# A change to a kernel

A Trainium2 kernel in Tile for eight cores. Each change is traced through the code before it is run; then its result is given, and at the end why.

## The inputs

From the reference program:

~~~python
kernel_name = 'mk_adaln_d1_jaxref_r4_ea2fef'
~~~

The reference program's inputs, by name, type and shape, before any split over the cores:

~~~text
L0_attn_x: bfloat16 [8, 512, 256]
L0_attn_ln_gamma: bfloat16 [256]
L0_attn_ln_beta: bfloat16 [256]
L0_attn_W_in: bfloat16 [1024, 256]
L0_attn_conv_w: bfloat16 [512, 1, 4]
L0_attn_conv_b: bfloat16 [512]
L0_attn_W_out: bfloat16 [256, 512]
L0_attn_A: bfloat16 [16, 16]
L0_attn_Bm: bfloat16 [16, 512]
L0_attn_Cm: bfloat16 [16, 512]
L0_ffn_w1: bfloat16 [8, 256, 1024]
L0_ffn_b1: bfloat16 [8, 1024]
L0_ffn_w2: bfloat16 [8, 1024, 256]
L0_ffn_b2: bfloat16 [8, 256]
L0_ffn_wr: bfloat16 [256, 8]
L0_ffn_br: bfloat16 [8]
L0_c: bfloat16 [8, 256]
L0_wmod: bfloat16 [256, 1536]
~~~

## The kernel

This version passes the check below. Parts that the changes do not touch are left out, as marked.

~~~python
import concourse.bass as bass
import concourse.tile as tile
from concourse import mybir
from concourse.libnrt import PhysicalAddress, get_dma_mask_from_physical, logical_to_physical_core_id
from concourse.kernels.custom_comms.operand import DstId, remote_transfer
BF = mybir.dt.bfloat16
FH = mybir.dt.float16
F32 = mybir.dt.float32
I32 = mybir.dt.int32
U32 = mybir.dt.uint32
ET = mybir.EngineType
OP = mybir.AluOpType
AF = mybir.ActivationFunctionType
AX = mybir.AxisListType
EPS = 1e-5
KEEP = set("""b1 erow slr x2 xh fin ident identh onesH iota_h pcol gsb mT c1T gT gb2 vals slot P gate ds4 b1T pcol_i vec ot_0 ot_1""".split()) | {
    f"w{m}_{e}" for m in (1, 2) for e in range(8)}
BLK = (0, 1, 4, 5)
CORES = ("core_a", "core_b", "hbm")
def input_shard_spec():
    return {
        "L0_attn_x": (CORES, None, None),
        "L0_c": (CORES, None),
    }
def kernel(tc, ins, outs):
# ... lines 26 to 30 left out
    with ExitStack() as ctx:
        cp = ctx.enter_context(tc.tile_pool(name="cp", bufs=1))
        every = cp.tile([128, 4, 8, 256], BF, name="every")
        actx = ExitStack()
        cur = {"p": cp}
        def T(name, shape, dt=F32):
            return (cp if name in KEEP else cur["p"]).tile(shape, dt, name=name)
        cur["p"] = actx.enter_context(tc.tile_pool(name="ap", bufs=1))
        wp = actx.enter_context(tc.tile_pool(name="wp", bufs=2))
# ... lines 40 to 45 left out
        wmod = T("wmod", [128, 2, 1536], BF)
        wmod_v = wmod_d[:, :].rearrange("(k p) n -> p k n", p=128)
        nc.sync.dma_start(out=wmod[:, :, 0:512], in_=wmod_v[:, :, 0:512])
        win = T("win", [128, 8, 256], BF)
        win_v = win_d[:, :].rearrange("(h p q) d -> p h q d", h=2, p=128)
# ... lines 51 to 53 left out
        nc.sync.dma_start(out=bm[:], in_=ins["L0_attn_Bm"][:, :])
        nc.sync.dma_start(out=wmod[:, :, 512:1536], in_=wmod_v[:, :, 512:1536])
        wout = T("wout", [128, 2, 512], BF)
        nc.sync.dma_start(out=wout[:], in_=wout_d[:, :].rearrange("(k p) i -> p k i", p=128))
        a_nat = T("a_nat", [16, 16], BF)
        convw = T("convw", [128, 4, 4], BF)
# ... lines 60 to 62 left out
        nc.sync.dma_start(out=vrow[0:16, :], in_=ins["L0_ffn_b2"][:, :].rearrange("e (k d) -> (e k) d", k=2))
        wr = T("wr", [128, 2, 8], BF)
        nc.sync.dma_start(out=wr[:], in_=ins["L0_ffn_wr"][:, :].rearrange("(k p) e -> p k e", p=128))
        cm = T("cm", [128, 512], BF)
        convb_h = T("convb_h", [128, 4], BF)
# ... lines 68 to 73 left out
        man = ctx.enter_context(tc.manual_schedule(engines={ET.PE, ET.DVE, ET.Activation, ET.Pool}))
        onesb = T("onesb", [128, 128], BF)
        nc.vector.memset(onesb[:], 1.0)
        onesf = T("onesf", [128, 128])
        nc.vector.memset(onesf[:], 1.0)
# ... lines 79 to 81 left out
        nc.scalar.activation(warm[:], onesf[0:1, 0:8], AF.Silu)
        ident = T("ident", [128, 128], BF)
        nc.gpsimd.affine_select(out=ident[:], in_=onesb[:], pattern=[[-1, 128]], compare_op=OP.is_equal,
                                fill=0.0, base=0, channel_multiplier=1)
        nc.gpsimd.dma_start(out=a_nat[:], in_=ins["L0_attn_A"][:, :])
        nc.gpsimd.dma_start(out=convw[:], in_=ins["L0_attn_conv_w"][:, :, :].rearrange("(p q) o k -> p q (o k)", p=128))
        sel = T("sel", [128, 128], BF)
        nc.gpsimd.affine_select(out=sel[:], in_=onesb[:], pattern=[[1, 128]], compare_op=OP.is_equal,
                                fill=0.0, base=-112, channel_multiplier=-1)
        pw_all = T("pw", [128, 9, 32])
# ... lines 92 to 101 left out
        mrow_b, m8row_b = T("mrow_b", [128, 144], BF), T("m8row_b", [128, 128], BF)
        br = T("br", [128, 8], BF)
        m64row_b = T("m64row_b", [128, 112], BF)
        for t_ in (pw_all[:], br[:], cm[:], mrow[:], m8row[:], m64row[:]):
            nc.vector.memset(t_, 0.0)
        for r_ in (mrow, m8row, m64row):
            nc.vector.tensor_copy(r_[0:16, 0:16], ident[0:16, 0:16])
        nc.gpsimd.dma_start(out=cm[0:16, :], in_=ins["L0_attn_Cm"][:, :])
        nc.gpsimd.dma_start(out=br[0:1, :], in_=ins["L0_ffn_br"][:].rearrange("(o e) -> o e", o=1))
        for t_ in (btl[:], state[:], hcar[:], mrow_b[:], m8row_b[:], m64row_b[:], xp[:, :, 0:3], c3[:], zbt[:, :, 0:112], z2[:, 0:112]):
            nc.vector.memset(t_, 0.0)
# ... lines 113 to 120 left out
        def rstd_of(var, name, between=()):
            between = list(between)
            def gap():
                if between:
                    between.pop(0)()
            n = var.shape[-1]
            ve, yi, t, r = T(name + "v", [128, n]), T(name + "i", [128, n], I32), T(name + "t", [128, n]), T(name, [128, n])
            nc.vector.tensor_scalar_add(ve[:], var, EPS)
# ... lines 129 to 134 left out
            nc.vector.scalar_tensor_tensor(out=t[:], in0=t[:], scalar=0.6122585141758884, in1=ve[:], op0=OP.mult, op1=OP.mult)
            gap()
            nc.vector.scalar_tensor_tensor(out=t[:], in0=t[:], scalar=-2.0429872213244833, in1=t[:], op0=OP.add, op1=OP.mult)
            gap()
            nc.vector.scalar_tensor_tensor(out=r[:], in0=t[:], scalar=1.8759771596373278, in1=y, op0=OP.add, op1=OP.mult)
            while between:
                gap()
            return r
        def stats(dst, src):
            st = wp.tile([128, 6], F32, name="bnst", bufs=4)
            nc.vector.bn_stats(out=st[:], in_=src)
            return lambda: nc.vector.bn_aggr(out=dst, in_=st[:])
        def gatefix(out, g, name):
            sg, ab = T(name + "s", list(g.shape)), T(name + "a", list(g.shape))
            nc.vector.tensor_scalar(out=sg[:], in0=g, scalar1=0.0, scalar2=2.0, op0=OP.is_ge, op1=OP.mult)
            nc.vector.scalar_tensor_tensor(out=ab[:], in0=g, scalar=-1.0, in1=g, op0=OP.mult, op1=OP.max)
            nc.vector.tensor_scalar_max(ab[:], ab[:], 0.25)
            nc.vector.scalar_tensor_tensor(out=out, in0=sg[:], scalar=-1.0, in1=ab[:], op0=OP.add, op1=OP.mult)
        with tc.tile_pool(name="pa", bufs=1, space=bass.MemoryType.PSUM) as pa:
            def MM():
                return pa.tile([128, 512], F32, name="mm", bufs=8)
            def TR():
                return MM()[:].bitcast(BF)[:, 0:512]
            def SM():
                return MM()[:, 0:128]
            wps = MM()
            def spin(n, after=None):
                if after is not None:
                    nc.tensor.matmul(wps[0:4, 0:4], after, after, start=True, stop=True)
                for _ in range(n):
                    nc.tensor.matmul(wps[:], ident[:], ident[:].unsqueeze(1).broadcast_to([128, 4, 128]), start=True, stop=True)
            S = T("S", [128, 2, 128], BF)
            Sf = T("Sf", [128, 2])
            Sc = T("Sc", [128, 2, 2], BF)
            def power(k):
                ps = SM()
                nc.tensor.matmul(ps[0:16, 0:16], pw[k - 1][:, 16:32], pw[k - 1][:, 0:16], start=True, stop=True)
                nc.tensor.matmul(ps[0:16, 16:32], pw[k - 1][:, 0:16], pw[k - 1][:, 16:32], start=True, stop=True)
                nc.scalar.copy(pw[k][0:16, :], ps[0:16, 0:32])
            def modmm(o, c0, w, start=True):
                for k in range(2):
                    nc.tensor.matmul(o, S[:, k, :], wmod[:, k, c0:c0 + w], start=(start and k == 0), stop=(k == 1))
            def row(r, k, have, take):
                ps = SM()
                nc.tensor.matmul(ps[0:16, 0:take * 16], pw[k][:, 0:16], r[:, 0:take * 16], start=True, stop=True)
                return lambda: nc.scalar.copy(r[0:16, have * 16:(have + take) * 16], ps[0:16, 0:take * 16])
            winT = T("winT", [128, 2, 8, 128], BF)
            def wint(hh, k):
                ps = TR()
                for q in range(4):
                    nc.tensor.transpose(ps[:, q * 128:(q + 1) * 128], win[:, hh * 4 + q, k * 128:(k + 1) * 128], ident[:])
                return lambda: nc.scalar.copy(winT[:, k, hh * 4:hh * 4 + 4, :].rearrange("p q n -> p (q n)"), ps[:])
            xT = T("xT", [128, 2, 512], BF)
            def xtr(k):
                ps = TR()
                for j in range(4):
                    nc.tensor.transpose(ps[:, j * 128:(j + 1) * 128], x[:, j, k * 128:(k + 1) * 128], ident[:])
                return lambda: nc.scalar.copy(xT[:, k, :], ps[:])
            mv1, mv2, mv3 = T("mv1", [128, 4, 2]), T("mv2", [128, 4, 2]), T("mv3", [128, 4, 2])
            sa, ca1, ga = modbc[:, 0, :], modbc[:, 1, :], modbc[:, 2, :]
            diag = T("diag", [128, 4, 128], BF)
            convwf = T("convwf", [128, 16])
            def mkdiag(lo, hi):
                for i in range(lo, hi):
                    nc.gpsimd.tensor_scalar(out=diag[:, i, :], in0=ident[:], scalar1=convwf[:, i:i + 1], scalar2=None, op0=OP.mult)
            spin(3)
            psca, pssa = MM(), MM()
            psc_ = MM()
            for k in range(2):
                nc.tensor.matmul(psc_[:, k * 128:(k + 1) * 128], c_row[0:1, k * 128:(k + 1) * 128], onesb[0:1, 0:128],
                                 start=True, stop=True)
            psA = TR()
            nc.tensor.transpose(psA[0:16, 0:16], a_nat[:], ident[0:16, 0:16])
            nc.tensor.matmul(psca[:, 0:256], o128[:], onesb[:].unsqueeze(1).broadcast_to([128, 2, 128]), start=True, stop=False)
            nc.scalar.activation(S[:], psc_[:, 0:256].rearrange("p (k n) -> p k n", k=2), AF.Silu)
            nc.scalar.copy(pw[0][0:16, 0:16], a_nat[:])
            nc.scalar.copy(pw[0][0:16, 16:32], psA[0:16, 0:16])
            nc.scalar.activation(Sf[:], psc_[:, 0:256:128], AF.Silu)
            nc.gpsimd.tensor_copy(Sc[:, :, 0], Sf[:])
            nc.gpsimd.tensor_sub(Sc[:, :, 1], Sf[:], Sc[:, :, 0])
            nc.gpsimd.tensor_copy(convwf[:], convw[:].rearrange("p q k -> p (q k)"))
            mkdiag(0, 4)
            spin(1)
            modmm(psca[:, 0:256], 256, 256, start=False)
            power(1)
            nc.scalar.copy(ca1, psca[:, 0:256])
# ... lines 221 to 231 left out
            def vmul(j):
                nc.vector.scalar_tensor_tensor(out=v[:, j, :], in0=x[:, j, :], scalar=mv1[:, j, 0:1], in1=ca1,
                                               op0=OP.subtract, op1=OP.mult)
            def hadd(j):
                nc.vector.scalar_tensor_tensor(out=h[:, j, :], in0=v[:, j, :], scalar=rs1[:, j:j + 1], in1=sa,
                                               op0=OP.mult, op1=OP.add)
            idle = lambda: None
            rs1 = rstd_of(mv1[:, :, 1], "rs1", [idle, idle, lambda: vmul(0), idle, lambda: vmul(1)])
            nc.vector.scalar_tensor_tensor(out=nb1[:], in0=mv1[:, :, 0], scalar=-1.0, in1=rs1[:], op0=OP.mult, op1=OP.mult)
# ... lines 241 to 253 left out
            w00 = wint(0, 0)
            spin(1)
            power(5)
            r3 = row(mrow, 3, 8, 1)
# ... lines 258 to 263 left out
            hadd(1)
            ag0 = stats(mv2[:, 0, :], h[:, 0, :])
            hadd(2)
            ag1 = stats(mv2[:, 1, :], h[:, 1, :])
            ag2 = stats(mv2[:, 2, :], h[:, 2, :])
            ag0()
            ag1()
            ag3 = stats(mv2[:, 3, :], h[:, 3, :])
            ag2()
            ag3()
            rs2 = rstd_of(mv2[:, :, 1], "rs2")
            nb2 = T("nb2", [128, 4])
            nc.vector.scalar_tensor_tensor(out=nb2[:, 3:4], in0=mv2[:, 3, 0:1], scalar=-1.0, in1=rs2[:, 3:4], op0=OP.mult, op1=OP.mult)
            hn = T("hn", [128, 4, 256], BF)
            for j in range(3):
                nc.vector.tensor_scalar(out=hn[:, j, :], in0=h[:, j, :], scalar1=mv2[:, j, 0:1], scalar2=rs2[:, j:j + 1],
                                        op0=OP.subtract, op1=OP.mult)
            w01 = wint(0, 1)
            spin(1)
            power(6)
            r8b = row(m8row, 5, 4, 4)
            nc.scalar.copy(m64row[0:16, 16:32], pw[6][0:16, 16:32])
            r8b()
            w01()
            w10 = wint(1, 0)
            spin(1)
            power(7)
            w10()
            w11 = wint(1, 1)
            psv = TR()
            nc.tensor.transpose(psv[:, 0:20], vrow[0:20, :], ident[0:20, 0:20])
            bmT = T("bmT", [128, 4, 16], BF)
            psb = TR()
            for q in range(4):
                nc.tensor.transpose(psb[:, q * 16:(q + 1) * 16], bm[:, q:512:4], ident[0:16, 0:16])
            power(8)
            nc.scalar.copy(vec[:], psv[:, 0:20])
            nc.scalar.copy(bmT[:].rearrange("p q s -> p (q s)"), psb[:, 0:64])
            psg = MM()
            modmm(psg[:, 0:256], 512, 256)
            nc.scalar.activation(hn[:, 3, :], h[:, 3, :], AF.Identity, bias=nb2[:, 3:4], scale=rs2[:, 3:4])
            psb2 = MM()
            for q in range(4):
                nc.tensor.matmul(psb2[0:16, 0:256], bmT[:, q, :], win[:, q, :], start=(q == 0), stop=(q == 3))
# ... lines 308 to 310 left out
            for k in (1, 0):
                for j in range(4):
                    nc.tensor.transpose(psx[k][:, j * 128:(j + 1) * 128], hn[:, j, k * 128:(k + 1) * 128], ident[:])
            gaf = T("gaf", [128, 256])
            nc.vector.tensor_scalar(out=xnT[:, 0, :], in0=psx[0][:], scalar1=gam[:, 0:1], scalar2=bet[:, 0:1], op0=OP.mult, op1=OP.add)
# ... lines 316 to 318 left out
            for k in range(2):
                ps = SM()
                nc.tensor.matmul(ps[:, 0:128], btl[:, k * 128:(k + 1) * 128], mrow[:, 0:128], start=True, stop=True)
                zc.append(ps)
            ra()
            for k in range(2):
                nc.scalar.copy(zbt[:, k, 112:240], zc[k][:, 0:128])
            gatefix(gaf[:], ga, "gfr")
            def xproj(q):
                ps = MM()
                for k in range(2):
                    nc.tensor.matmul(ps[:], winT[:, k, q, :], xnT[:, k, :], start=(k == 0), stop=(k == 1))
                nc.scalar.copy(xp[:, q, 3:515], ps[:])
# ... lines 332 to 334 left out
            def zproj(q):
                psz = MM()
                for k in range(2):
                    nc.tensor.matmul(psz[:], winT[:, k, 4 + q, :], xnT[:, k, :], start=(k == 0), stop=(k == 1))
                nc.scalar.activation(tz[:, q, :], psz[:], AF.Tanh, scale=0.5)
            def conv(q):
                psc = MM()
                for tap in range(4):
                    nc.tensor.matmul(psc[:], diag[:, q * 4 + tap, :], xp[:, q, tap:tap + 512], start=(tap == 0), stop=(tap == 3))
                nc.scalar.activation(xc[:, q, :], psc[:], AF.Silu, bias=convb[:, q:q + 1])
            def dconv(q):
                tp = [wp.tile([128, 512], BF, name=f"tp{i}", bufs=2) for i in range(4)]
                def taps():
                    for tap in range(4):
                        nc.vector.tensor_scalar(out=tp[tap][:], in0=xp[:, q, tap:tap + 512],
                                                scalar1=convwf[:, q * 4 + tap:q * 4 + tap + 1], scalar2=None, op0=OP.mult)
                def sums():
                    nc.vector.tensor_add(tp[0][:], tp[0][:], tp[1][:])
                    nc.vector.tensor_add(tp[2][:], tp[2][:], tp[3][:])
                    nc.vector.tensor_add(tp[0][:], tp[0][:], tp[2][:])
                return taps, sums, lambda: nc.scalar.activation(xc[:, q, :], tp[0][:], AF.Silu, bias=convb[:, q:q + 1])
            nc.gpsimd.tensor_copy(mrow_b[0:16, :], mrow[0:16, :])
            nc.gpsimd.tensor_copy(m8row_b[0:16, :], m8row[0:16, :])
# ... lines 358 to 373 left out
            s1 = T("s1", [128, 64], BF)
            ps = SM()
            n = 0
            for i in range(8):
# ... lines 378 to 380 left out
                    n += 1
            nc.scalar.copy(s1[:], ps[:, 0:64])
            ps2 = SM()
            nc.tensor.matmul(ps2[:, 0:128], sel[:], m8row_b[:], start=True, stop=True)
            nc.scalar.copy(z2[:, 112:240], ps2[:, 0:128])
            w11()
            xproj(2)
            z3 = T("z3", [128, 112], BF)
            ps3 = SM()
            nc.tensor.matmul(ps3[:, 0:112], sel[:], m64row_b[:], start=True, stop=True)
            nc.scalar.copy(z3[:], ps3[:, 0:112])
            s2 = T("s2", [128, 8], BF)
            ps = SM()
            for i in range(8):
                nc.tensor.matmul(ps[:, 0:8], z2[:, (7 - i) * 16:(7 - i) * 16 + 128], s1[:, i:64:8], start=(i == 0), stop=(i == 7))
            nc.scalar.copy(s2[:], ps[:, 0:8])
            a1()
            c1_()
            psT = SM()
            for c in range(12):
                for k in range(2):
                    nc.tensor.matmul(psT[:, c * 2:c * 2 + 2], wmod[:, k, c * 128:(c + 1) * 128], Sc[:, k, :], start=(k == 0), stop=(k == 1))
            ps = SM()
            for k in range(7):
                nc.tensor.matmul(ps[0:16, k + 1:8], z3[:, k * 16:(k + 1) * 16], s2[:, 0:7 - k], start=(k == 0), stop=(k == 6),
                                 skip_group_check=True)
            nc.scalar.copy(c3[0:16, 1:8], ps[0:16, 1:8])
            t3()
            mT = T("mT", [128, 12])
            nc.vector.reduce_sum(mT[:], psT[:, 0:24].rearrange("p (c v) -> p c v", v=2), axis=AX.X)
            saT, sbT = mT[:, 0:2], mT[:, 6:8]
            zproj(1)
            ps = SM()
            for jc in range(1, 8):
                nc.tensor.matmul(ps[0:16, jc * 8:(jc + 1) * 8], ident[:, (jc - 1) * 16:jc * 16], s2[:], start=(jc == 1), stop=False,
                                 skip_group_check=True)
            for jc in range(8):
                nc.tensor.matmul(ps[0:16, jc * 8:(jc + 1) * 8], m8row_b[:, jc * 16:(jc + 1) * 16], c3[:], start=False, stop=True,
                                 skip_group_check=True)
            nc.scalar.copy(hcar[0:16].rearrange("p c j -> p j c"), ps[0:16, 0:64].rearrange("p (j c) -> p j c", j=8))
            c1T = T("c1T", [128, 2, 2])
            nc.vector.tensor_scalar_add(c1T[:], mT[:].rearrange("p (a b k) -> p a b k", a=2, b=3)[:, :, 1, :], 1.0)
            ca1T, cb1T = c1T[:, 0, :], c1T[:, 1, :]
            gT = T("gT", [128, 2, 2])
            gatefix(gT[:], mT[:].rearrange("p (a b k) -> p a b k", a=2, b=3)[:, :, 2, :], "gfc")
            gaT, gbT = gT[:, 0, :], gT[:, 1, :]
            a3()
            zproj(3)
            c3_()
            dg = T("dg", [128, 2, 128], BF)
            for k in range(2):
                nc.gpsimd.tensor_scalar(out=dg[:, k, :], in0=ident[:], scalar1=gaT[:, k:k + 1], scalar2=0.5, op0=OP.mult, op1=OP.mult)
            def bc8(v):
                return v.unsqueeze(2).broadcast_to([128, 2, 8])
            C = T("C", [128, 2, 32])
            wg, wg2 = T("wg", [128, 2, 8]), T("wg2", [128, 2, 8])
            rA, rG = T("rA", [128, 2, 2, 32], BF), T("rG", [128, 2, 2, 8], BF)
            kc = T("kc", [128, 4, 8])
            nc.gpsimd.tensor_tensor(out=C[:, :, 0:8], in0=wr[:], in1=bc8(cb1T), op=OP.mult)
            nc.gpsimd.tensor_tensor(out=C[:, :, 24:32], in0=wr[:], in1=bc8(sbT), op=OP.mult)
            nc.gpsimd.tensor_tensor(out=wg[:], in0=C[:, :, 0:8], in1=bc8(gaT), op=OP.mult)
            nc.gpsimd.tensor_tensor(out=C[:, :, 8:16], in0=wg[:], in1=bc8(ca1T), op=OP.mult)
            nc.gpsimd.tensor_tensor(out=C[:, :, 16:24], in0=wg[:], in1=bc8(saT), op=OP.mult)
            nc.gpsimd.tensor_scalar(out=wg2[:], in0=wg[:], scalar1=0.5, scalar2=None, op0=OP.mult)
            nc.gpsimd.tensor_copy(rA[:, :, 0, :], C[:])
            nc.gpsimd.tensor_copy(rG[:, :, 0, :], wg2[:])
            nc.gpsimd.tensor_sub(rA[:, :, 1, :], C[:], rA[:, :, 0, :])
            nc.gpsimd.tensor_sub(rG[:, :, 1, :], wg2[:], rG[:, :, 0, :])
            t2()
            ps = MM()
            for j in range(8):
                nc.tensor.matmul(ps[0:16, j * 64:(j + 1) * 64], ident[:, j * 16:(j + 1) * 16], s1[:], start=(j == 0), stop=False,
                                 skip_group_check=True)
            for j in range(8):
                nc.tensor.matmul(ps[0:16, j * 64:(j + 1) * 64], mrow_b[:, (j + 1) * 16:(j + 2) * 16],
                                 hcar[:].rearrange("p c j -> p (c j)"), start=False, stop=True, skip_group_check=True)
            nc.scalar.copy(state[0:16].rearrange("p n j -> p j n"), ps[0:16, :].rearrange("p (j n) -> p j n", j=8))
            state_f = state[:].rearrange("p n j -> p (n j)")
            a2()
            conv(0)
            zproj(0)
            c2_()
            def gate(q):
                psy = MM()
                nc.tensor.matmul(psy[:], ident[:], xc[:, q, :], start=True, stop=False)
                nc.tensor.matmul(psy[:], cm[:, q:512:4], state_f, start=False, stop=True)
                nc.vector.scalar_tensor_tensor(out=yT[:, q, :], in0=tz[:, q, :], scalar=1.0, in1=psy[:], op0=OP.add, op1=OP.mult)
            woutT = T("woutT", [128, 4, 256], BF)
            def woutt(k):
                ps = MM()
                for q in range(4):
                    nc.tensor.matmul(ps[:, q * 128:(q + 1) * 128], wout[:, k, q:512:4], dg[:, k, :], start=True, stop=True)
                return lambda: nc.scalar.copy(woutT[:, :, k * 128:(k + 1) * 128], ps[:].rearrange("p (q n) -> p q n", q=4))
            gate(1)
            gate(3)
            zproj(2)
            wt0 = woutt(0)
            wt0()
            wt1 = woutt(1)
            wt1()
            nc.scalar.activation(warm[:], onesf[0:1, 0:8], AF.Gelu)
            gate(0)
            psk = SM()
            for v_ in range(2):
                for k in range(2):
                    nc.tensor.matmul(psk[:, 0:32], onesb[:], rA[:, k, v_, :], start=(k == 0 and v_ == 0), stop=False, skip_group_check=True)
            nc.tensor.matmul(psk[:, 24:32], onesb[:], br[:], start=False, stop=True, skip_group_check=True)
            psw = SM()
            for q in range(4):
                for k in range(2):
                    nc.tensor.matmul(psw[:, q * 16:(q + 1) * 16], wout[:, k, q:512:4], rG[:, k].rearrange("p v e -> p (v e)"),
                                     start=(k == 0), stop=(k == 1))
            gate(2)
            ww, wwb = T("ww", [128, 4, 8]), T("wwb", [128, 4, 2, 8], BF)
            XW = T("XW", [128, 4, 16])
            nc.vector.reduce_sum(ww[:], psw[:, 0:64].rearrange("p (q v e) -> p q e v", q=4, v=2), axis=AX.X)
            nc.scalar.copy(kc[:].rearrange("p a e -> p (a e)"), psk[:, 0:32])
            csum, csp, cst, lb = [kc[:, i, :].unsqueeze(1).broadcast_to([128, 4, 8]) for i in range(4)]
            iota_h = T("iota_h", [128, 512], FH)
            iota_i = T("iota_i", [128, 512], I32)
            pcol_i = T("pcol_i", [128, 4], I32)
            nc.gpsimd.iota(iota_i[:], pattern=[[1, 512]], base=0, channel_multiplier=0)
            nc.gpsimd.iota(pcol_i[:], pattern=[[128, 4]], base=0, channel_multiplier=1)
            before = T("before", [128, 128], BF)
            nc.gpsimd.affine_select(out=before[:], in_=onesb[:], pattern=[[1, 128]], compare_op=OP.is_gt,
                                    fill=0.0, base=0, channel_multiplier=-1)
            iota8 = T("iota8", [128, 8])
            pcol = T("pcol", [128, 4])
            identh = T("identh", [128, 128], FH)
            onesH = T("onesH", [128, 128], FH)
            nc.gpsimd.tensor_copy(iota8[:], iota_i[:, 0:8])
            nc.gpsimd.tensor_copy(iota_h[:], iota_i[:])
            nc.gpsimd.tensor_copy(pcol[:], pcol_i[:])
            nc.gpsimd.tensor_copy(onesH[:], onesb[:])
            nc.gpsimd.tensor_copy(identh[:], ident[:])
            gb2 = T("gb2", [128, 8, 2])
            for dt_ in range(2):
                nc.gpsimd.tensor_scalar(out=gb2[:, :, dt_], in0=vec[:, dt_:16:2], scalar1=gbT[:, dt_:dt_ + 1], scalar2=None, op0=OP.mult)
            nc.gpsimd.memset(b1[:], 0.0)
            nc.gpsimd.dma_start(out=b1[0:8, :], in_=ins["L0_ffn_b1"][:, :])
            gsb = T("gsb", [128, 2, 1024], BF)
            nc.gpsimd.memset(gsb[:, :, 512:1024], 0.0)
            ots = [T(f"ot_{i}", [128, 2, 512], BF) for i in range(2)]
            for o in ots:
                nc.gpsimd.memset(o[:], 0.0)
            erow = T("erow", [128, 8, 512], BF)
            nc.gpsimd.tensor_copy(erow[:], ident[:, 0:8].unsqueeze(2).broadcast_to([128, 8, 512]))
            def tok(v):
                return v.unsqueeze(2).broadcast_to([128, 4, 8])
            px = [MM(), MM()]
            psl = SM()
            pxj = [px[j // 2][:, (j % 2) * 256:(j % 2) * 256 + 256] for j in range(4)]
            def outp(j, q):
                nc.tensor.matmul(pxj[j], yT[:, q, j * 128:(j + 1) * 128], woutT[:, q, :], start=(q == 1 and j % 2 == 0), stop=False,
                                 skip_group_check=True)
            psX = SM()
            for j in range(4):
                for k in range(2):
                    nc.tensor.matmul(psX[:, j * 32:(j + 1) * 32].rearrange("p (v e) -> p v e", v=2), xT[:, k, j * 128:(j + 1) * 128], rA[:, k, :, 0:16],
                                     start=(k == 0), stop=(k == 1))
            nc.vector.reduce_sum(XW[:], psX[:].rearrange("p (j v e) -> p j e v", j=4, v=2), axis=AX.X)
            nc.vector.tensor_copy(wwb[:, :, 0, :], ww[:])
            nc.vector.tensor_sub(wwb[:, :, 1, :], ww[:], wwb[:, :, 0, :])
            LA, Lt = T("LA", [128, 4, 8]), T("Lt", [128, 4, 8])
            nc.vector.tensor_tensor(out=LA[:], in0=csp, in1=tok(mv1[:, :, 0]), op=OP.mult)
            nc.vector.tensor_tensor(out=Lt[:], in0=XW[:, :, 0:8], in1=cst, op=OP.add)
            nc.vector.tensor_sub(LA[:], XW[:, :, 8:16], LA[:])
            nc.vector.tensor_tensor(out=LA[:], in0=LA[:], in1=tok(rs1[:]), op=OP.mult)
            nc.vector.tensor_add(LA[:], LA[:], Lt[:])
            for q in (1, 3, 0):
                for j in range(4):
                    outp(j, q)
            for j in range(4):
                nc.tensor.matmul(pxj[j], ident[:], xga[:, j, :], start=False, stop=False, skip_group_check=True)
            for j2 in (0, 2):
                for j in (j2, j2 + 1):
                    outp(j, 2)
            for j in range(4):
                for q in range(4):
                    nc.tensor.matmul(psl[:, j * 16:(j + 1) * 16], yT[:, q, j * 128:(j + 1) * 128],
                                     wwb[:, q].rearrange("p v e -> p (v e)"), start=(q == 0), stop=(q == 3))
            ag = [stats(mv3[:, j, :], pxj[j]) for j in range(2)]
            spin(2)
            ag += [stats(mv3[:, j, :], pxj[j]) for j in range(2, 4)]
            for f in ag:
# ... lines 566 to 569 left out
            Lm = T("Lm", [128, 4, 8])
            spin(3, mv3[:].rearrange("p j v -> p (j v)")[:, 0:4])
            rs3 = rstd_of(mv3[:, :, 1], "rs3", [
                lambda: nc.vector.reduce_sum(Lt[:], psl[:, 0:64].rearrange("p (j v e) -> p j e v", j=4, v=2), axis=AX.X),
                lambda: nc.vector.tensor_tensor(out=Lm[:], in0=csum, in1=tok(mv3[:, :, 0]), op=OP.mult),
                lambda: nc.vector.tensor_add(LA[:], LA[:], Lt[:]),
                lambda: None,
                lambda: nc.vector.tensor_sub(LA[:], LA[:], Lm[:]),
            ])
            spin(1, rs3[:])
            nb3 = T("nb3", [128, 4])
            nc.vector.tensor_tensor(out=LA[:], in0=LA[:], in1=tok(rs3[:]), op=OP.mult)
            nc.vector.scalar_tensor_tensor(out=nb3[:], in0=mv3[:, :, 0], scalar=-1.0, in1=rs3[:], op0=OP.mult, op1=OP.mult)
            nc.vector.tensor_tensor(out=lg[:], in0=LA[:], in1=lb, op=OP.add)
            spin(2, lg[:, 0, 0:4])
            for j in range(4):
                nc.scalar.activation(xh[:, j, :], pxj[j], AF.Identity, bias=nb3[:, j:j + 1], scale=rs3[:, j:j + 1])
            mx, ix = T("mx", [128, 4, 8]), T("ix", [128, 4, 8], U32)
            for j in range(4):
                nc.vector.max(mx[:, j, :], lg[:, j, :])
            for j in range(4):
                nc.vector.max_index(ix[:, j, :], mx[:, j, :], lg[:, j, :])
            oc = T("oc", [128, 4, 16], BF)
            i8b = iota8[:].unsqueeze(1).broadcast_to([128, 4, 8])
            ixb = ix[:, :, 0].unsqueeze(2).broadcast_to([128, 4, 8])
            nc.vector.tensor_tensor(out=oc[:, :, 0:8], in0=i8b, in1=ixb, op=OP.is_equal)
            nc.vector.tensor_tensor(out=oc[:, :, 8:16], in0=i8b, in1=ixb, op=OP.is_gt)
            psr, pst = SM(), SM()
            for i in range(4):
                nc.tensor.matmul(psr[:, 0:32], onesb[:], oc[:, i, 8:16].unsqueeze(1).broadcast_to([128, 4, 8]), start=(i == 0), stop=False,
                                 skip_group_check=True)
            for i in range(3):
                nc.tensor.matmul(psr[:, (i + 1) * 8:32], onesb[:], oc[:, i, 0:8].unsqueeze(1).broadcast_to([128, 3 - i, 8]),
                                 start=False, stop=False, skip_group_check=True)
            nc.tensor.matmul(psr[:, 0:32].rearrange("p (j e) -> p j e", j=4), before[:], oc[:, :, 0:8], start=False, stop=True,
                             skip_group_check=True)
            for j in range(4):
                nc.tensor.matmul(pst[:, 0:16], onesb[:], oc[:, j, :], start=(j == 0), stop=(j == 3))
            b1T = T("b1T", [128, 4, 8])
            psB = TR()
            for n, i in enumerate(BLK):
                nc.tensor.transpose(psB[:, n * 128:(n + 1) * 128], b1[:, i * 128:(i + 1) * 128], ident[:])
            nc.scalar.copy(b1T[:], psB[:].rearrange("p (n e) -> p n e", n=4)[:, :, 0:8])
            sl3 = T("sl3", [128, 4, 8])
# ... lines 614 to 616 left out
            slr = T("slr", [128, 512], FH)
            nc.vector.reduce_sum(slot[:], sl3[:], axis=AX.X)
            nc.vector.tensor_scalar_max(vals[:, 0:8], pst[0:1, 0:8], 48.0)
            nc.vector.tensor_copy(vals[:, 8:16], pst[0:1, 8:16])
            P = T("P", [128, 4, 512], BF)
            for j in range(4):
                nc.vector.tensor_scalar(out=P[:, j, :], in0=iota_h[:], scalar1=slot[:, j:j + 1], scalar2=None, op0=OP.is_equal)
            why = "counts of 512 tokens computed on this core"
            def counts(eng, *shape):
                _, v = nc.values_load_multi_w_load_instructions(vals[0:1, 0:8], engines=[eng.engine], min_val=48, max_val=512,
                                                                skip_runtime_bounds_check_because=why)
                def setup(e):
                    eng.move_shape([eng.shape_register(e)], [[(1, v[e]), *shape]])
                    if eng is nc.scalar and e >= 2:
                        eng.move_shape([eng.shape_register(8 + e)], [[(1, v[e]), (1, 1), (1, 1), (1, 1)]])
                for e in range(2 if eng is nc.scalar else 8):
                    setup(e)
                return setup
            _, vb = nc.values_load_multi_w_load_instructions(vals[0:1, 8:16], engines=[ET.DVE], min_val=0, max_val=512,
                                                             skip_runtime_bounds_check_because=why)
# ... lines 637 to 639 left out
            for j in range(4):
                nc.vector.tensor_scalar(out=ds4[:, j, :], in0=identh[:], scalar1=slot[:, j:j + 1], scalar2=None, op0=OP.mult)
            pg = [MM(), MM(), MM(), MM()]
            pieces = [(0, 0, 512), (1, 0, 256), (1, 256, 128), (1, 384, 128)]
            for i, (k, c, w) in enumerate(pieces):
# ... lines 645 to 657 left out
        cur["p"] = ctx.enter_context(tc.tile_pool(name="mp", bufs=1, reuse_waits="tile"))
        wp = ctx.enter_context(tc.tile_pool(name="wm", bufs=2, reuse_waits="tile"))
        OT = [T(f"OT{i}", [128, 1024], BF) for i in range(2)]
        PT = T("PT", [128, 4, 512], BF)
        with tc.tile_pool(name="pm", bufs=1, space=bass.MemoryType.PSUM) as pm:
            def W(dt=F32):
                return pm.tile([128, 2, 512], F32, name="w", bufs=3)
            def Q():
                return pm.tile([128, 512], F32, name="q", bufs=2)
            hms, ges = {}, {}
            def window(e):
                ges[e] = wp.tile([128, 2, 512], BF, name="ge", bufs=3)
                nc.vector.tensor_copy(ges[e][:], gsb[:, :, bass.ds(vb[e], 512)])
            def up(e, lo, hi):
# ... lines 672 to 675 left out
                if lo == 0:
                    hms[e] = wp.tile([128, 8, 512], BF, name="hm", bufs=2)
# ... lines 678 to 740 left out
            O = T("O", [128, 4, 256], BF)
# ... lines 742 to 766 left out
                def route(src_logical, dst_logical):
                    node = arm.node_id_4 & 1
                    a = logical_to_physical_core_id(src_logical % 128, node, trn_type="TRN2")
                    b = logical_to_physical_core_id(dst_logical % 128, node, trn_type="TRN2")
                    return PhysicalAddress.from_phys(b), get_dma_mask_from_physical(a, b)
# ... lines 772 to 786 left out
~~~

## The check

Each version is built for the chip and then run in the instruction-level simulator with its race detector on. The run must end, and the outputs must be finite and agree with the reference within bounds. A version can fail by a data race, a semaphore race, a deadlock, NaN or inf, wrong values, a read of memory that it has not written, or a refusal by the build. The simulator fills memory that was never written with NaN and refuses most reads of bytes that still belong to an earlier tile. Tile gives a tile its slot at its first write; tiles of one tag take their slots in the order in which the code first writes them, while other ready work may be reordered; a deadlock over slots is found when the kernel is built. The race detector takes semaphore waits and drains, with what follows from them, as order. Queue order serves between TensorE's matmuls and transposes, except in the row-tile case below; on another engine it does not order a compute instruction's write after an earlier compute instruction's read, whatever the distance. It also counts as data races, when nothing orders them, two engines on one PSUM bank and 32-partition quadrant, reads included; two matmuls from different row tiles of one tiling mode into one bank and quadrant; and two Pool instructions in which different Q7 cores both read or both write the same 16 partitions, the cores being counted from each operand's start partition. A wait on an engine's compute instruction covers its earlier compute instructions. Most reads of SBUF or PSUM bytes last written under another tensor's name are refused, padding included.

## Change 1, to the kernel above

~~~diff
--- before.py
+++ after.py
@@ -150,6 +150,13 @@
             nc.vector.scalar_tensor_tensor(out=ab[:], in0=g, scalar=-1.0, in1=g, op0=OP.mult, op1=OP.max)
             nc.vector.tensor_scalar_max(ab[:], ab[:], 0.25)
             nc.vector.scalar_tensor_tensor(out=out, in0=sg[:], scalar=-1.0, in1=ab[:], op0=OP.add, op1=OP.mult)
+        def gatefix_pool(out, g, name):
+            sg, ab = T(name + "s", list(g.shape)), T(name + "a", list(g.shape))
+            nc.gpsimd.tensor_scalar(out=sg[:], in0=g, scalar1=0.0, scalar2=2.0, op0=OP.is_ge, op1=OP.mult)
+            nc.gpsimd.tensor_scalar(out=sg[:], in0=sg[:], scalar1=1.0, scalar2=None, op0=OP.subtract)
+            nc.gpsimd.tensor_tensor(out=ab[:], in0=sg[:], in1=g, op=OP.mult)
+            nc.gpsimd.tensor_scalar(out=ab[:], in0=ab[:], scalar1=0.25, scalar2=None, op0=OP.max)
+            nc.gpsimd.tensor_tensor(out=out, in0=sg[:], in1=ab[:], op=OP.mult)
         with tc.tile_pool(name="pa", bufs=1, space=bass.MemoryType.PSUM) as pa:
             def MM():
                 return pa.tile([128, 512], F32, name="mm", bufs=8)
@@ -279,14 +286,45 @@
                 nc.vector.tensor_scalar(out=hn[:, j, :], in0=h[:, j, :], scalar1=mv2[:, j, 0:1], scalar2=rs2[:, j:j + 1],
                                         op0=OP.subtract, op1=OP.mult)
             w01 = wint(0, 1)
-            spin(1)
+            psT = SM()
+            for c in range(12):
+                for k in range(2):
+                    nc.tensor.matmul(psT[:, c * 2:c * 2 + 2], wmod[:, k, c * 128:(c + 1) * 128], Sc[:, k, :], start=(k == 0), stop=(k == 1))
+            psTs = T("psTs", [128, 24])
+            nc.scalar.copy(psTs[:], psT[:, 0:24])
+            mT = T("mT", [128, 12])
+            nc.gpsimd.tensor_add(mT[:], psTs[:, 0:24:2], psTs[:, 1:24:2])
+            saT, sbT = mT[:, 0:2], mT[:, 6:8]
+            c1T = T("c1T", [128, 2, 2])
+            nc.gpsimd.tensor_scalar_add(c1T[:], mT[:].rearrange("p (a b k) -> p a b k", a=2, b=3)[:, :, 1, :], 1.0)
+            ca1T, cb1T = c1T[:, 0, :], c1T[:, 1, :]
+            gT = T("gT", [128, 2, 2])
+            gatefix_pool(gT[:], mT[:].rearrange("p (a b k) -> p a b k", a=2, b=3)[:, :, 2, :], "gfc")
+            gaT, gbT = gT[:, 0, :], gT[:, 1, :]
+            dg = T("dg", [128, 2, 128], BF)
+            for k in range(2):
+                nc.gpsimd.tensor_scalar(out=dg[:, k, :], in0=ident[:], scalar1=gaT[:, k:k + 1], scalar2=0.5, op0=OP.mult, op1=OP.mult)
+            def bc8(v):
+                return v.unsqueeze(2).broadcast_to([128, 2, 8])
+            C = T("C", [128, 2, 32])
+            wg, wg2 = T("wg", [128, 2, 8]), T("wg2", [128, 2, 8])
+            rA, rG = T("rA", [128, 2, 2, 32], BF), T("rG", [128, 2, 2, 8], BF)
+            nc.gpsimd.tensor_tensor(out=C[:, :, 0:8], in0=wr[:], in1=bc8(cb1T), op=OP.mult)
+            nc.gpsimd.tensor_tensor(out=C[:, :, 24:32], in0=wr[:], in1=bc8(sbT), op=OP.mult)
+            nc.gpsimd.tensor_tensor(out=wg[:], in0=C[:, :, 0:8], in1=bc8(gaT), op=OP.mult)
+            nc.gpsimd.tensor_tensor(out=C[:, :, 8:16], in0=wg[:], in1=bc8(ca1T), op=OP.mult)
+            nc.gpsimd.tensor_tensor(out=C[:, :, 16:24], in0=wg[:], in1=bc8(saT), op=OP.mult)
+            nc.gpsimd.tensor_scalar(out=wg2[:], in0=wg[:], scalar1=0.5, scalar2=None, op0=OP.mult)
+            nc.gpsimd.tensor_copy(rA[:, :, 0, :], C[:])
+            nc.gpsimd.tensor_copy(rG[:, :, 0, :], wg2[:])
+            nc.gpsimd.tensor_sub(rA[:, :, 1, :], C[:], rA[:, :, 0, :])
+            nc.gpsimd.tensor_sub(rG[:, :, 1, :], wg2[:], rG[:, :, 0, :])
             power(6)
             r8b = row(m8row, 5, 4, 4)
             nc.scalar.copy(m64row[0:16, 16:32], pw[6][0:16, 16:32])
             r8b()
             w01()
             w10 = wint(1, 0)
-            spin(1)
             power(7)
             w10()
             w11 = wint(1, 1)
@@ -396,19 +434,26 @@
             nc.scalar.copy(s2[:], ps[:, 0:8])
             a1()
             c1_()
-            psT = SM()
-            for c in range(12):
+            psK = MM()
+            psk, psw, psX = psK[:, 0:32], psK[:, 32:96], psK[:, 128:256]
+            for v_ in range(2):
                 for k in range(2):
-                    nc.tensor.matmul(psT[:, c * 2:c * 2 + 2], wmod[:, k, c * 128:(c + 1) * 128], Sc[:, k, :], start=(k == 0), stop=(k == 1))
+                    nc.tensor.matmul(psk[:, 0:32], onesb[:], rA[:, k, v_, :], start=(k == 0 and v_ == 0), stop=False, skip_group_check=True)
+            nc.tensor.matmul(psk[:, 24:32], onesb[:], br[:], start=False, stop=True, skip_group_check=True)
+            for q in range(4):
+                for k in range(2):
+                    nc.tensor.matmul(psw[:, q * 16:(q + 1) * 16], wout[:, k, q:512:4], rG[:, k].rearrange("p v e -> p (v e)"),
+                                     start=(k == 0), stop=(k == 1))
+            for j in range(4):
+                for k in range(2):
+                    nc.tensor.matmul(psX[:, j * 32:(j + 1) * 32].rearrange("p (v e) -> p v e", v=2), xT[:, k, j * 128:(j + 1) * 128], rA[:, k, :, 0:16],
+                                     start=(k == 0), stop=(k == 1))
             ps = SM()
             for k in range(7):
                 nc.tensor.matmul(ps[0:16, k + 1:8], z3[:, k * 16:(k + 1) * 16], s2[:, 0:7 - k], start=(k == 0), stop=(k == 6),
                                  skip_group_check=True)
             nc.scalar.copy(c3[0:16, 1:8], ps[0:16, 1:8])
             t3()
-            mT = T("mT", [128, 12])
-            nc.vector.reduce_sum(mT[:], psT[:, 0:24].rearrange("p (c v) -> p c v", v=2), axis=AX.X)
-            saT, sbT = mT[:, 0:2], mT[:, 6:8]
             zproj(1)
             ps = SM()
             for jc in range(1, 8):
@@ -417,35 +462,12 @@
             for jc in range(8):
                 nc.tensor.matmul(ps[0:16, jc * 8:(jc + 1) * 8], m8row_b[:, jc * 16:(jc + 1) * 16], c3[:], start=False, stop=True,
                                  skip_group_check=True)
+            kxw = T("kxw", [128, 256])
             nc.scalar.copy(hcar[0:16].rearrange("p c j -> p j c"), ps[0:16, 0:64].rearrange("p (j c) -> p j c", j=8))
-            c1T = T("c1T", [128, 2, 2])
-            nc.vector.tensor_scalar_add(c1T[:], mT[:].rearrange("p (a b k) -> p a b k", a=2, b=3)[:, :, 1, :], 1.0)
-            ca1T, cb1T = c1T[:, 0, :], c1T[:, 1, :]
-            gT = T("gT", [128, 2, 2])
-            gatefix(gT[:], mT[:].rearrange("p (a b k) -> p a b k", a=2, b=3)[:, :, 2, :], "gfc")
-            gaT, gbT = gT[:, 0, :], gT[:, 1, :]
+            nc.scalar.copy(kxw[:], psK[:, 0:256])
             a3()
             zproj(3)
             c3_()
-            dg = T("dg", [128, 2, 128], BF)
-            for k in range(2):
-                nc.gpsimd.tensor_scalar(out=dg[:, k, :], in0=ident[:], scalar1=gaT[:, k:k + 1], scalar2=0.5, op0=OP.mult, op1=OP.mult)
-            def bc8(v):
-                return v.unsqueeze(2).broadcast_to([128, 2, 8])
-            C = T("C", [128, 2, 32])
-            wg, wg2 = T("wg", [128, 2, 8]), T("wg2", [128, 2, 8])
-            rA, rG = T("rA", [128, 2, 2, 32], BF), T("rG", [128, 2, 2, 8], BF)
-            kc = T("kc", [128, 4, 8])
-            nc.gpsimd.tensor_tensor(out=C[:, :, 0:8], in0=wr[:], in1=bc8(cb1T), op=OP.mult)
-            nc.gpsimd.tensor_tensor(out=C[:, :, 24:32], in0=wr[:], in1=bc8(sbT), op=OP.mult)
-            nc.gpsimd.tensor_tensor(out=wg[:], in0=C[:, :, 0:8], in1=bc8(gaT), op=OP.mult)
-            nc.gpsimd.tensor_tensor(out=C[:, :, 8:16], in0=wg[:], in1=bc8(ca1T), op=OP.mult)
-            nc.gpsimd.tensor_tensor(out=C[:, :, 16:24], in0=wg[:], in1=bc8(saT), op=OP.mult)
-            nc.gpsimd.tensor_scalar(out=wg2[:], in0=wg[:], scalar1=0.5, scalar2=None, op0=OP.mult)
-            nc.gpsimd.tensor_copy(rA[:, :, 0, :], C[:])
-            nc.gpsimd.tensor_copy(rG[:, :, 0, :], wg2[:])
-            nc.gpsimd.tensor_sub(rA[:, :, 1, :], C[:], rA[:, :, 0, :])
-            nc.gpsimd.tensor_sub(rG[:, :, 1, :], wg2[:], rG[:, :, 0, :])
             t2()
             ps = MM()
             for j in range(8):
@@ -480,21 +502,11 @@
             wt1()
             nc.scalar.activation(warm[:], onesf[0:1, 0:8], AF.Gelu)
             gate(0)
-            psk = SM()
-            for v_ in range(2):
-                for k in range(2):
-                    nc.tensor.matmul(psk[:, 0:32], onesb[:], rA[:, k, v_, :], start=(k == 0 and v_ == 0), stop=False, skip_group_check=True)
-            nc.tensor.matmul(psk[:, 24:32], onesb[:], br[:], start=False, stop=True, skip_group_check=True)
-            psw = SM()
-            for q in range(4):
-                for k in range(2):
-                    nc.tensor.matmul(psw[:, q * 16:(q + 1) * 16], wout[:, k, q:512:4], rG[:, k].rearrange("p v e -> p (v e)"),
-                                     start=(k == 0), stop=(k == 1))
             gate(2)
             ww, wwb = T("ww", [128, 4, 8]), T("wwb", [128, 4, 2, 8], BF)
             XW = T("XW", [128, 4, 16])
-            nc.vector.reduce_sum(ww[:], psw[:, 0:64].rearrange("p (q v e) -> p q e v", q=4, v=2), axis=AX.X)
-            nc.scalar.copy(kc[:].rearrange("p a e -> p (a e)"), psk[:, 0:32])
+            nc.vector.reduce_sum(ww[:], kxw[:, 32:96].rearrange("p (q v e) -> p q e v", q=4, v=2), axis=AX.X)
+            kc = kxw[:, 0:32].rearrange("p (a e) -> p a e", a=4)
             csum, csp, cst, lb = [kc[:, i, :].unsqueeze(1).broadcast_to([128, 4, 8]) for i in range(4)]
             iota_h = T("iota_h", [128, 512], FH)
             iota_i = T("iota_i", [128, 512], I32)
@@ -533,12 +545,7 @@
             def outp(j, q):
                 nc.tensor.matmul(pxj[j], yT[:, q, j * 128:(j + 1) * 128], woutT[:, q, :], start=(q == 1 and j % 2 == 0), stop=False,
                                  skip_group_check=True)
-            psX = SM()
-            for j in range(4):
-                for k in range(2):
-                    nc.tensor.matmul(psX[:, j * 32:(j + 1) * 32].rearrange("p (v e) -> p v e", v=2), xT[:, k, j * 128:(j + 1) * 128], rA[:, k, :, 0:16],
-                                     start=(k == 0), stop=(k == 1))
-            nc.vector.reduce_sum(XW[:], psX[:].rearrange("p (j v e) -> p j e v", j=4, v=2), axis=AX.X)
+            nc.vector.reduce_sum(XW[:], kxw[:, 128:256].rearrange("p (j v e) -> p j e v", j=4, v=2), axis=AX.X)
             nc.vector.tensor_copy(wwb[:, :, 0, :], ww[:])
             nc.vector.tensor_sub(wwb[:, :, 1, :], ww[:], wwb[:, :, 0, :])
             LA, Lt = T("LA", [128, 4, 8]), T("Lt", [128, 4, 8])
~~~

### Trace

1. The hunks in order:
- `gatefix_pool`: a new helper of five Pool instructions on `sg` and `ab`.
- After `w01 = wint(0, 1)`: one `spin(1)` goes. The `psT` matmuls, a new `psTs` [128, 24] copied by ScalarE, and the chain `mT`, `c1T`, `gT`, `dg`, `C`, `wg`, `wg2`, `rA`, `rG` come in, all on Pool. A second `spin(1)` after `w10` also goes.
- After `c1_()`: the `psT` matmuls leave. One bank `psK = MM()` is viewed as `psk` 0:32, `psw` 32:96 and `psX` 128:256, and three matmul groups write it.
- The `mT` reduce on VectorE leaves.
- After the `hcar` group: `kxw` [128, 256] is allocated and `nc.scalar.copy(kxw[:], psK[:, 0:256])` added. The old `c1T`, `gT`, `dg`, `C` to `rG` blocks and the tile `kc` leave.
- After `gate(0)`: the old `psk` and `psw` tiles and matmuls leave. `ww` and `kc` now read `kxw`.
- Before `LA`: the old `psX` leaves, and `XW` reads `kxw[:, 128:256]`.

2. `gatefix_pool` arithmetic. The first instruction gives `sg` = 2 for g >= 0 and 0 otherwise; subtracting 1 gives +1 or -1. `ab = sg * g` is |g|, then the max with 0.25, then `out = sg * ab`. The old helper gives (sg - 1) * max(|g|, 0.25). For g = -0.1 both give -0.25; for g = 0.5 both give 0.5. The values agree.

3. Pool operands: does any touch PSUM, which the Trainium skill's PSUM page forbids to GpSimd? `mT` is formed from `psTs[:, 0:24:2]` and `psTs[:, 1:24:2]`, both SBUF, because `nc.scalar.copy(psTs[:], psT[:, 0:24])` evacuates first. `ident`, `wr`, `gaT`, `saT`, `sbT`, `cb1T` and `ca1T` are SBUF. All operands start at partition 0 and span 128, so each Q7 core stays on its own 16 partitions. Dependent pairs such as `sg` then `ab` are tracked through the tiles by Tile. No fault is found here.

4. `psT` coverage: c = 0 writes columns 0:2, c = 5 writes 10:12, c = 11 writes 22:24. For each c, k = 0 starts and k = 1 accumulates before the next start, so the bank-wide bit clear of a start hits only finished pairs. Columns 0:24 are exactly what the copy reads. `Sc` is written by Pool before `mkdiag`, and `wmod` by two DMAs covering 0:512 and 512:1536. Pairs (2c, 2c+1) are added by the stride-2 slices, as the old reduce over v did. This closes.

5. Could the earlier position deadlock? The chain is PE `psT`, ACT `psTs`, Pool `mT` to `rG`. The Pool work issued before it in the printed lines (such as `Sc`, `convwf`, `mkdiag`) needs only earlier results, and `wr` comes by a queued sync DMA. ACT takes the `psTs` copy before `w01()`, and that copy needs only matmuls issued after `wint(0, 1)`. Slots around it: `wps`, the tile of `w01` and `psT`, then `power(6)` and `r8b`: five of eight among the printed tiles, and each has a later ACT reader that does not depend on a later slot. No cycle is seen.

6. `psK` slot lifetime. It is first written after `c1_()` and released after the `kxw` copy. In between come the `z3` tile, the `zproj(1)` tile and the `hcar` tile, each emptied by ACT before `kxw`. With `wps` that is five live slots at most among the printed tiles. The matmuls need `rA` and `rG`, which Pool produces without waiting on any of these tiles. `br` is filled by memset and DMA, `wout` by DMA; the call sites of `xtr` that fill `xT` are in left-out lines, and the old code read `xT` later, so its position relative to this point is not shown. No cycle follows from the printed lines.

7. Three groups in one bank: does a start of a later one destroy an earlier sum? The PSUM page states that `first_mm` clears bits, not data, over the bank's written quadrants. `psk` runs four matmuls on 0:32 with one start, then the `br` matmul accumulates onto 24:32 where the bits are set; it is complete before `psw` begins. For `psw`, q = 0 writes 32:48, q = 1 48:64, q = 3 80:96, each started at k = 0 and finished at k = 1. For `psX`, j = 0 writes 128:160, j = 1 160:192, j = 3 224:256, likewise. TensorE writes land in issue order. Every sum is finished before the next start, so the values survive.

8. Is every column that `nc.scalar.copy(kxw[:], psK[:, 0:256])` reads written in `psK`? Written: 0:32, then 32 + 3*16 + 16 = 96, so 32:96, then 128:256. That is 32 + 64 + 128 = 224 columns. The copy reads 256. Columns 96:128 remain: 32 fp32 columns, 128 bytes per partition on all 128 partitions. No matmul addresses them; a start clears written-bits but writes no data outside its output.

9. Does anything else put bytes there under the name of `psK`? `psK` is a fresh `MM()` tile, and its only views are `psk`, `psw` and `psX`; `psX` starts at 128, not 96. There is no memset of it and no other use in the added lines. Its slot is one of eight of tag "mm", used before by others: tiles such as those of `xproj`, which write all 512 columns, or narrower ones. So columns 96:128 hold either an earlier tile's bytes or memory never written. Both are refused at the copy, whatever slot is assigned.

10. Would it be harmless because those columns are never used? `kc` reads `kxw` 0:32, `ww` 32:96 and `XW` 128:256, so no value in 96:128 reaches an output. The ScalarE copy nevertheless reads the PSUM bytes, and the check refuses the read itself. The fault stands on every schedule, since no ordering supplies a writer.

11. Remaining consumers. `ww` regroups 64 columns as q, v, e, matching the old layout. `kc` as `p (a e)` with a = 4 gives 8 columns for each of `csum`, `csp`, `cst`, `lb`. `XW` regroups 128 columns as j, v, e with e = 16, matching the psX matmul layout. SBUF grows by about 1 KiB (`kxw` 1024 plus `psTs` 96, less `kc` 128). The dropped `spin` calls wrote only `wps`. Nothing further is found.

12. Weighing: steps 2 to 7 and 11 show no other fault in printed lines. Steps 8 to 10 give one that is certain on every schedule: the 256-wide evacuation crosses a 32-column gap that no instruction writes in `psK`. The forecast is a refused read of unwritten or foreign PSUM bytes at the `kxw` copy.

Verdict before the run: it reads memory that it has not written, or goes out of bounds (chance of passing: 4 in 100).

### Result

The version read memory that it had not written, or went out of bounds.

~~~text
concourse.bass_interp.WorkerFailure: Worker process crashed during simulation: 1 (exit code 1), 2 (exit code 1), 3 (exit code 1), 4 (exit code 1), 5 (exit code 1), 6 (exit code 1), 7 (exit code 1), 8 (exit code 1)
Worker 1 raised RuntimeError: Attempt to read data for psum tensor mm_614 (id: 44) accessed memory that's potentially conflicting with
- mm_564 (line 162, id: 38)
(The other workers' errors are in this exception's `raised`, and on stderr.)
~~~

## Trying a fix

Steps 8 and 9 found it: the refused read of `mm_614` fits `psK`, and `mm_564` is the earlier tile whose bytes still fill columns 96:128. A repair must keep the evacuation inside written columns; splitting the copy at the gap leaves every view unchanged.

~~~diff
--- before.py
+++ after.py
@@ -465,5 +465,6 @@
             kxw = T("kxw", [128, 256])
             nc.scalar.copy(hcar[0:16].rearrange("p c j -> p j c"), ps[0:16, 0:64].rearrange("p (j c) -> p j c", j=8))
-            nc.scalar.copy(kxw[:], psK[:, 0:256])
+            nc.scalar.copy(kxw[:, 0:96], psK[:, 0:96])
+            nc.scalar.copy(kxw[:, 128:256], psK[:, 128:256])
             a3()
             zproj(3)
~~~

The two copies read exactly 0:96 and 128:256, which the three matmul groups write, and the consumers read only those columns of `kxw`. The bank stays live until the second copy, with no slot request between the two. What remains is a fault that the first one hid; the traced consumers and complete groups make that unlikely. Chance of passing: 88 in 100.

The patched version passed the check.

The pass confirms that the gap in columns 96:128 was the whole fault that the check met; the patched version was not run on a chip. The patch cures it: the stray read is gone, and no order is added beyond one more ScalarE copy. It gives up the single evacuation of `psK`, and `kxw` keeps 32 columns that nothing writes or reads. The `psTs` copy needs no mending: it reads 0:24, all written.

## Why change 1 failed

The deciding rule is the check's refusal of a read of bytes last written under another tensor's name. Before the change `psk`, `psw` and `psX` each had a tile of its own, and each was read only over the columns that its matmuls wrote: 32, 64 and 128.

On a chip the failing version would copy stale words into `kxw` 96:128, which no reader uses. By the code only the checker objects.

The trace in hindsight. The forecast was right, and step 8 decided it, with step 9 ruling out another writer. One clause of step 5 is false in the printed lines: `wps`, one of its five tiles, has no ACT reader, since only `spin` writes it and no printed line reads it; the count of five stands, and the forecast does not rest on that clause. The result settles step 9's choice between never-written and foreign bytes: the message names an earlier tile. The pass of the patched version, which keeps the moved chain and the shared bank, agrees with steps 2 to 7 as far as the simulator goes. Steps 5 and 6 rested in part on left-out lines, for the slot counts and for the call sites of `xtr`.

To carry over. When several small PSUM tiles are merged into one bank and evacuated by a single copy, add up the columns that the matmuls write and compare them with the copied range, gaps between views included.
